# A change to a kernel

A Trainium2 kernel in Tile for eight cores. Each change is traced through the code before it is run; then its result is given, and at the end why.

## The inputs

The reference program's inputs, by name, type and shape, before any split over the cores:

~~~text
L0_attn_x: bfloat16 [8, 512, 128]
L0_ffn_gate_weight: bfloat16 [64, 128]
L0_ffn_e_bias: bfloat16 [64]
L0_ffn_w1: bfloat16 [64, 64, 128]
L0_ffn_w2: bfloat16 [64, 128, 64]
L0_ffn_w3: bfloat16 [64, 64, 128]
L0_ffn_shared_gate: bfloat16 [128, 128]
L0_ffn_shared_up: bfloat16 [128, 128]
L0_ffn_shared_down: bfloat16 [128, 128]
~~~

## The kernel

This version passes the check below.

~~~python
import ml_dtypes
import numpy as np
import concourse.bass as bass
from concourse import mybir
BF = mybir.dt.bfloat16
FP16 = mybir.dt.float16
F32 = mybir.dt.float32
ACT = mybir.ActivationFunctionType
ALU = mybir.AluOpType
AX = mybir.AxisListType
GROUPS = [list(range(8))]
def input_shard_spec():
    a = ("core_a", "core_b", "hbm")
    return {
        "L0_attn_x": (a, None, None),
        "L0_ffn_w1": (a, None, None),
        "L0_ffn_w2": (a, None, None),
        "L0_ffn_w3": (a, None, None),
    }
def kernel(tc, ins, outs):
    nc = tc.nc
    x, gate, ebias = ins["L0_attn_x"], ins["L0_ffn_gate_weight"], ins["L0_ffn_e_bias"]
    w1, w2, w3 = ins["L0_ffn_w1"], ins["L0_ffn_w2"], ins["L0_ffn_w3"]
    sg, su, sd = ins["L0_ffn_shared_gate"], ins["L0_ffn_shared_up"], ins["L0_ffn_shared_down"]
    out = outs[0]
    bf = ml_dtypes.bfloat16
    ident = np.eye(128, dtype=np.float32)
    p = np.arange(128)
    before = (p[:, None] < p[None, :]).astype(np.float32)
    cb_np = np.concatenate([before] * 3 + [before + ident] * 4, axis=1).astype(bf)
    tiny = np.broadcast_to(-(np.arange(64) + 1) * 1e-20, (128, 64)).astype(np.float32)
    hmask = (p[:, None] // 8 == np.arange(16)[None, :]).astype(np.float32)
    ca_np = np.concatenate([ident.astype(bf), hmask.view(bf), hmask.astype(bf)], axis=1)
    cf_np = np.concatenate([tiny, ident], axis=1).astype(np.float32)
    lt_np = -(np.arange(9)[None, :] < np.arange(8)[:, None]).astype(np.float32)
    lt_np[:, 8] = 128.5
    ca_d = nc.inline_tensor(ca_np, name="ca_tab")
    cb_d = nc.inline_tensor(cb_np, name="cb_tab")
    cf_d = nc.inline_tensor(cf_np, name="cf_tab")
    lt_d = nc.inline_tensor(lt_np, name="lt_tab")
    wk_d = [nc.dram_tensor(f"wk_dram{t}", [2, 32, 256], BF) for t in range(2)]
    xh_d = nc.dram_tensor("xh_dram", [16, 512, 8], BF)
    from contextlib import ExitStack
    BANK = 2048
    with ExitStack() as es:
        cp = es.enter_context(tc.sbuf_pool(name="const", bufs=1))
        wp = es.enter_context(tc.sbuf_pool(name="work", bufs=2))
        fb = es.enter_context(tc.sbuf_pool(name="fb", bufs=1))
        pp = es.enter_context(tc.psum_pool(name="pp", bufs=1))
        def ptile(shape, dt, tag, bank, bufs=1):
            return pp.tile(shape, dt, name=tag, tag=tag, offset=bank * BANK, bufs=bufs)
        def rt(shape, dt=F32):
            return ptile(shape, dt, f"rt{flip[0]}", 7 - flip[0])
        flip = [0]
        nmh = cp.tile([128, 1], F32, name="nmh")
        nc.gpsimd.memset(nmh[:], -0.5)
        euler = cp.tile([128, 1], F32, name="euler")
        nc.gpsimd.memset(euler[:], float(np.e))
        zero = cp.tile([128, 512], BF, name="zero")
        nc.vector.memset(zero[:], 0.0)
        def warm(n, width=512):
            pz = ptile([128, 512], F32, "po", 6)
            for _ in range(n):
                nc.tensor.matmul(pz[:, 0:width], zero[:, 0:128], zero[:, 0:width], start=True, stop=True)
        ones = cp.tile([128, 1], BF, name="ones")
        nc.gpsimd.memset(ones[:], 1.0)
        mean_w = cp.tile([128, 1], BF, name="mean_w")
        nc.gpsimd.memset(mean_w[:], 1.0 / 512)
        xm = cp.tile([128, 4, 16, 128], BF, name="xm")
        nc.vector.memset(xm[:, 0, 8:16], 0.0)
        nc.vector.memset(xm[:, 1], 0.0)
        nc.gpsimd.memset(xm[:, 2:4], 0.0)
        warm(5)
        ca = cp.tile([128, 176], BF, name="ca")
        nc.scalar.dma_start(out=ca[:], in_=ca_d[:, :])
        x_sb = cp.tile([128, 4, 128], BF, name="x_sb")
        nc.sync.dma_start(out=x_sb[:], in_=x[0].rearrange("(p k) d -> p k d", k=4))
        cf = cp.tile([128, 192], F32, name="cf")
        nc.sync.dma_start(out=cf[:], in_=cf_d[:, :])
        idb = ca[:, 0:128]
        hmb = ca[:, 160:176]
        hm = ca[:, 128:160].bitcast(F32)
        tiny_t, idf = cf[:, 0:64], cf[:, 64:192]
        graw = cp.tile([64, 128], BF, name="graw")
        nc.sync.dma_start(out=graw[:], in_=gate[:, :])
        w13raw = cp.tile([128, 2, 4, 128], BF, name="w13raw")
        w2raw = cp.tile([128, 8, 64], BF, name="w2raw")
        nc.sync.dma_start(out=w13raw[:, 0], in_=w1.rearrange("e f h -> (e f) h").rearrange("(q p) h -> p q h", p=128))
        nc.sync.dma_start(out=w13raw[:, 1], in_=w3.rearrange("e f h -> (e f) h").rearrange("(q p) h -> p q h", p=128))
        nc.sync.dma_start(out=w2raw[:], in_=w2.rearrange("e h f -> h e f"))
        xT = cp.tile([128, 512], BF, name="xT")
        pts2 = [ptile([128, 256], BF, "tt", 4, 2) for _ in range(2)]
        for k in range(4):
            nc.tensor.transpose(pts2[k // 2][:, (k % 2) * 128 : (k % 2 + 1) * 128], x_sb[:, k], idb)
        pmu = rt([128, 1])
        for k in range(4):
            nc.tensor.matmul(pmu[:], x_sb[:, k], mean_w[:], start=(k == 0), stop=(k == 3))
        nc.vector.tensor_copy(xT[:, 0:256], pts2[0][:])
        nc.scalar.copy(xT[:, 256:512], pts2[1][:])
        wbc = cp.tile([128, 2, 32, 256], BF, name="wbc")
        spare = wbc[:].rearrange("p t j c -> p (t j c)").rearrange("p (a b) -> p a b", b=512)
        xsq = spare[:, 31]
        def mask(eng, s, h):
            eng.tensor_scalar(xm[:, s, h], xT[:, s * 128 : (s + 1) * 128], hm[:, h : h + 1], None, ALU.mult)
        for h in list(range(8, 16)) + list(range(8)):
            s0 = 0 if h >= 8 else 1
            nc.sync.dma_start(
                out=xm[8 * h : 8 * h + 8, s0:4, h],
                in_=xT[8 * h : 8 * h + 8, s0 * 128 : 512].rearrange("p (s t) -> p s t", t=128),
            )
        eb_b = cp.tile([128, 64], BF, name="eb_b")
        nc.sync.dma_start(out=eb_b[:], in_=ebias[:].unsqueeze(0).broadcast_to([128, 64]))
        sraw = cp.tile([128, 3, 128], BF, name="sraw")
        nc.sync.dma_start(out=sraw[:, 0], in_=sg[:, :])
        nc.sync.dma_start(out=sraw[:, 1], in_=su[:, :])
        nc.sync.dma_start(out=sraw[:, 2], in_=sd[:, :])
        cb = cp.tile([128, 896], BF, name="cb")
        nc.sync.dma_start(out=cb[:], in_=cb_d[:, 0:896])
        ust = cb[:, 0:896]
        pid = nc.sync.partition_id()
        lt = cp.tile([64, 9], F32, name="lt")
        nc.sync.dma_start(out=lt[:], in_=lt_d[bass.ds(pid, 1), :].broadcast_to([64, 9]))
        for h in range(2):
            mask(nc.vector, 0, h)
        warm(1)
        musum = cp.tile([128, 1], F32, name="musum")
        muf = cp.tile([128, 16], F32, name="muf")
        mub = cp.tile([128, 2, 16], BF, name="mub")
        nc.scalar.copy(musum[:], pmu[:])
        nc.vector.tensor_scalar(muf[:], hm, musum[:], None, ALU.mult)
        nc.vector.tensor_copy(mub[:, 0], muf[:])
        nc.vector.tensor_tensor(mub[:, 1], muf[:], mub[:, 0], ALU.subtract)
        mu2 = cp.tile([128, 16], BF, name="mu2")
        nc.gpsimd.tensor_tensor(mu2[:], mub[:, 0], mub[:, 0], ALU.mult)
        nc.gpsimd.tensor_tensor(xsq, xT[:], xT[:], ALU.mult)
        for h in range(2, 8):
            mask(nc.vector, 0, h)
        scr = spare[:, 24:30].bitcast(F32).rearrange("p (c a) b -> p c (a b)", a=2)
        sco, prd, slow = scr[:, 0], scr[:, 1], scr[:, 2].rearrange("p (s d) -> p s d", s=4)
        bad = cp.tile([128, 64], BF, name="bad")
        badr = cp.tile([128, 1], BF, name="badr")
        c156 = cp.tile([128, 128], BF, name="c156")
        nc.gpsimd.memset(c156[:], 156.0)
        flag = cp.tile([128, 1], mybir.dt.int32, name="flag")
        nc.gpsimd.memset(slow, 0.0)
        mone = cp.tile([128, 1], F32, name="mone")
        nc.gpsimd.memset(mone[:], -1.0)
        def range_check(pnrm):
            for k in range(4):
                nc.tensor.matmul(pnrm[:, k], xsq[:, k * 128 : (k + 1) * 128], hmb, start=True, stop=False)
                nc.tensor.matmul(pnrm[:, k], c156[:], mu2[:], start=False, stop=True)
            nc.vector.tensor_scalar(bad[:], pnrm[:].rearrange("p k h -> p (k h)"), 75.0, 0.0, ALU.is_gt, ALU.add, accum_out=badr[:])
        def range_flag():
            pf = b7[0][:, 128:129]
            nc.tensor.matmul(pf, c156[:], badr[:], start=True, stop=True)
            nc.vector.tensor_copy(flag[:], pf)
        def slow_attention():
            rv = nc.gpsimd.value_load(flag[0:1, 0:1], min_val=0, max_val=156 * 128 * 64)
            with tc.If(rv > 0):
                g = nc.gpsimd
                kb = spare[:, 0:8].rearrange("p a (b d) -> p (a b) d", d=8)
                kc = spare[:, 8:24].bitcast(F32).rearrange("p (d a) b -> p d (a b)", a=2)
                def tree(v, n, op):
                    while n > 1:
                        n //= 2
                        if op == ALU.add:
                            g.tensor_tensor(v[..., 0:n], v[..., 0:n], v[..., n : 2 * n], ALU.add)
                        else:
                            g.tensor_tensor(v[..., 0:n], v[..., 0:n], v[..., n : 2 * n], ALU.subtract)
                            g.tensor_scalar(v[..., 0:n], v[..., 0:n], 0.0, None, ALU.max)
                            g.tensor_tensor(v[..., 0:n], v[..., 0:n], v[..., n : 2 * n], ALU.add)
                g.dma_start(out=xh_d.rearrange("h (k p) d -> p k h d", p=128)[:, 0], in_=x_sb[:, 0].rearrange("p (h d) -> p h d", d=8))
                for k in range(1, 4):
                    g.dma_start(out=xh_d.rearrange("h (k p) d -> p k h d", p=128)[:, k], in_=x_sb[:, k].rearrange("p (h d) -> p h d", d=8))
                for h in range(16):
                    g.dma_start(out=kb, in_=xh_d[h : h + 1].broadcast_to([128, 512, 8]))
                    km = fb.tile([128, 8], F32, name="km")
                    g.tensor_copy(kc, kb.rearrange("p k d -> p d k"))
                    tree(kc, 512, ALU.add)
                    g.tensor_scalar(km[:], kc[:, :, 0], 1.0 / 512, None, ALU.mult)
                    g.tensor_tensor(kc, kb.rearrange("p k d -> p d k"), km[:].unsqueeze(2).broadcast_to([128, 8, 512]), ALU.subtract)
                    q = fb.tile([128, 8], F32, name="q")
                    o8 = fb.tile([128, 8], F32, name="o8")
                    for s in range(4):
                        g.tensor_tensor(q[:], x_sb[:, s, h * 8 : h * 8 + 8], km[:], ALU.subtract)
                        g.tensor_scalar(sco, kc[:, 0], q[:, 0:1], None, ALU.mult)
                        for d in range(1, 8):
                            g.tensor_scalar(prd, kc[:, d], q[:, d : d + 1], None, ALU.mult)
                            g.tensor_tensor(sco, sco, prd, ALU.add)
                        g.tensor_copy(prd, sco)
                        tree(prd, 512, ALU.max)
                        g.tensor_scalar(sco, sco, prd[:, 0:1], -87.0, ALU.subtract, ALU.max)
                        g.tensor_tensor(sco, euler[:].broadcast_to([128, 512]), sco, ALU.pow)
                        for d in range(8):
                            g.tensor_tensor(prd, sco, kb[:, :, d], ALU.mult)
                            tree(prd, 512, ALU.add)
                            g.tensor_copy(o8[:, d : d + 1], prd[:, 0:1])
                        tree(sco, 512, ALU.add)
                        g.tensor_tensor(sco[:, 0:1], sco[:, 0:1], mone[:], ALU.pow)
                        g.tensor_scalar(slow[:, s, h * 8 : h * 8 + 8], o8[:], sco[:, 0:1], None, ALU.mult)
        V = cp.tile([128, 64, 9], FP16, name="V")
        ck = cp.tile([128, 64], F32, name="ck")
        PE = {mybir.EngineType.PE}
        b6, b7 = [], []
        def prep_values():
            b7.append(rt([128, 512]))
            pkey = b7[0][:, 0:64].rearrange("p (k h) -> p k h", k=4)
            for k in range(4):
                for c in range(2):
                    nc.tensor.matmul(pkey[:, k], xT[:, k * 128 : (k + 1) * 128], mub[:, c], start=(c == 0), stop=(c == 1))
            transposed_w(0)
            nc.scalar.activation(ck[:], pkey[:].rearrange("p k h -> p (k h)"), ACT.Exp, scale=-1.0)
        def transposed_w(m):
            if m == 0:
                b6.append(ptile([128, 2, 512], BF, "rt1", 6))
            for q in range(4):
                nc.tensor.transpose(b6[0][:, m, q * 128 : (q + 1) * 128], w13raw[:, m, q], idb)
            nc.vector.tensor_copy(wmine[:, m], b6[0][:, m])
        def prep_more_values():
            transposed_w(1)
            pnrm = ptile([128, 4, 16], F32, "tt", 4, 2)
            range_check(pnrm)
            nc.vector.tensor_copy(V[:, :, 8], ck[:])
            nc.vector.tensor_tensor(
                V[:, :, 0:8],
                x_sb[:].rearrange("p k (h d) -> p (k h) d", d=8),
                ck[:].unsqueeze(2).broadcast_to([128, 64, 8]),
                ALU.mult,
            )
        wmine = cp.tile([128, 3, 512], BF, name="wmine")
        wall = cp.tile([128, 8, 3, 512], BF, name="wall")
        sT = cp.tile([128, 3, 128], BF, name="sT")
        gT = cp.tile([128, 64], F32, name="gT")
        ebp = cp.tile([128, 64], F32, name="ebp")
        def prep_weights():
            ptw = b7[0][:, 256:512].bitcast(BF)
            for q in range(4):
                src = w2raw[:].rearrange("p e f -> p (e f)")[:, q * 128 : (q + 1) * 128]
                nc.tensor.transpose(ptw[:, q * 128 : (q + 1) * 128], src, idb)
                if q == 1:
                    yield
            yield
            nc.vector.tensor_copy(wmine[:, 2], ptw[:])
            yield
            with tc.collective(replica_groups=GROUPS, shared_outs=[wall[:]], sems=1) as cc:
                (recv,) = cc.sems
                cc.remote_dma_broadcast_einops(
                    wall[:].rearrange("p r m f -> p r (m f)"),
                    wmine[:].rearrange("p m f -> p (m f)"),
                    remote_sem=recv,
                    repeat="R p f -> S p R f",
                )
                yield
                yield from prep_shared()
                cc.wait_inc(recv, 16, acquire=[wall[:]])
            yield
        def prep_shared():
            b6.append(ptile([128, 512], F32, "rt1", 6))
            pts = b6[1][:, 256:512].bitcast(BF)
            for m in range(3):
                nc.tensor.transpose(pts[:, m * 128 : (m + 1) * 128], sraw[:, m], idb)
            nc.tensor.transpose(pts[:, 384:448], graw[:], idb[0:64, 0:64])
            yield
            nc.vector.tensor_copy(gT[:], pts[:, 384:448])
            nc.vector.tensor_scalar(ebp[:], eb_b[:], 0.5, None, ALU.add)
            yield
            nc.vector.tensor_copy(sT[:], pts[:, 0:384].rearrange("p (a b) -> p a b", a=3))
            yield
        x1 = cp.tile([128, 4, 128], F32, name="x1")
        x1T = cp.tile([128, 512], BF, name="x1T")
        Msel = cp.tile([128, 4, 64], BF, name="Msel")
        wTs = cp.tile([64, 512], F32, name="wTs")
        estash = cp.tile([128, 6, 16, 128], BF, name="estash")
        stash_ix = {(1, 0): 0, (2, 0): 1, (3, 0): 2, (2, 1): 3, (3, 1): 4, (3, 2): 5}
        def ln_stats(src):
            st = wp.tile([128, 6], F32, name="st")
            nc.vector.bn_stats(st[:], src)
            return ln_rest(st)
        def ln_rest(st):
            mv = wp.tile([128, 2], F32, name="mv", bufs=3)
            nc.vector.bn_aggr(mv[:], st[:])
            ve = wp.tile([128, 1], F32, name="ve")
            rs = wp.tile([128, 1], F32, name="rs", bufs=3)
            nc.gpsimd.tensor_scalar(ve[:], mv[:, 1:2], 1.0, 1e-5, ALU.mult, ALU.add)
            nc.gpsimd.tensor_tensor(rs[:], ve[:], nmh[:], ALU.pow)
            return mv, rs
        def layernorm(dst, src):
            mv, rs = ln_stats(src)
            nc.vector.tensor_scalar(dst, src, mv[:, 0:1], rs[:], ALU.subtract, ALU.mult)
        units = [(s_, h0, nh) for s_, nh in ((0, 2), (1, 2), (2, 4), (3, 8)) for h0 in range(0, 16, nh)]
        def scores(s, h0, nh):
            nk = 4 - s
            w = nh * 128
            if (s, h0) == (0, 0):
                spans = [(0, 2, ptile([128, 512], F32, "gu0", 0)), (2, 4, ptile([128, 512], F32, "gu1", 1))]
            else:
                spans = [(0, nk, ptile([128, 1024], F32, "S", 0, 2))]
            es_t = wp.tile([128, 1024], BF, name="es_t", bufs=5)
            for j0, j1, ps in spans:
                for jj in range(j0, j1):
                    for c in range(0, w, 512):
                        c1 = min(w, c + 512)
                        nc.tensor.matmul(
                            ps[:, (jj - j0) * w + c : (jj - j0) * w + c1],
                            xT[:, (s + jj) * 128 : (s + jj + 1) * 128],
                            xm[:, s, h0 : h0 + nh].rearrange("p h t -> p (h t)")[:, c:c1],
                            start=True,
                            stop=True,
                        )
                nc.scalar.activation(es_t[:, j0 * w : j1 * w], ps[:, 0 : (j1 - j0) * w], ACT.Exp)
            return es_t
        def keep_transposed(s, h0, nh, es_t):
            nk = 4 - s
            if nk == 1:
                return
            ptt = ptile([128, nk - 1, nh, 128], BF, "tt", 4, 2)
            for jj in range(1, nk):
                for i in range(nh):
                    nc.tensor.transpose(ptt[:, jj - 1, i], es_t[:, (jj * nh + i) * 128 : (jj * nh + i + 1) * 128], idb)
            i0 = stash_ix[(s + 1, s)]
            nc.vector.tensor_copy(estash[:, i0 : i0 + nk - 1, h0 : h0 + nh], ptt[:])
        def pv(s, h0, nh, es_t, po, i0=0, i1=None):
            for i in range(i0, i1 or nh):
                h = h0 + i
                for j in range(4):
                    lhs = (
                        es_t[:, ((j - s) * nh + i) * 128 : ((j - s) * nh + i + 1) * 128]
                        if j >= s
                        else estash[:, stash_ix[(s, j)], h]
                    )
                    nc.tensor.matmul(po[:, h], lhs, V[:, j * 16 + h], start=(j == 0), stop=(j == 3))
        def route(s, po):
            rc = wp.tile([128, 16], F32, name="rc")
            nc.vector.reciprocal(rc[:], po[:, :, 8])
            yield None
            att = wp.tile([128, 128], F32, name="att")
            nc.vector.tensor_tensor(
                att[:].rearrange("p (h d) -> p h d", d=8),
                po[:, :, 0:8],
                rc[:].unsqueeze(2).broadcast_to([128, 16, 8]),
                ALU.mult,
            )
            yield None
            nc.vector.copy_predicated(att[:], flag[:].broadcast_to([128, 128]), slow[:, s])
            yield 0
            ys = wp.tile([128, 128], F32, name="ys", bufs=3)
            nc.vector.tensor_tensor(ys[:], att[:], x_sb[:, s], ALU.add)
            yield None
            st = wp.tile([128, 6], F32, name="st")
            nc.vector.bn_stats(st[:], ys[:])
            yield None
            mv, rs = ln_rest(st)
            yield 1
            nc.vector.tensor_scalar(x1[:, s], ys[:], mv[:, 0:1], rs[:], ALU.subtract, ALU.mult)
            yield 2
            p1 = ptile([128, 128], F32, "gu1", 1) if s == 1 else b6[1][:, 0:128] if s == 0 else rt([128, 128])
            nc.tensor.transpose(p1[:], x1[:, s], idf)
            yield 3
            x1Tf = wp.tile([128, 128], F32, name="x1Tf")
            if s == 1:
                nc.vector.tensor_copy(x1T[:, 128:256], p1[:])
                nc.vector.tensor_copy(x1Tf[:], p1[:])
            else:
                nc.scalar.copy(x1Tf[:], p1[:])
            if s == 0:
                nc.scalar.copy(x1T[:, 0:128], p1[:])
            yield 4
            pl = ptile([128, 64], F32, "gu3", 3) if s == 1 else b6[1][:, 128:192] if s == 0 else rt([128, 64])
            nc.tensor.matmul(pl[:], x1Tf[:], gT[:], start=True, stop=True)
            th = wp.tile([128, 64], F32, name="th", bufs=4)
            nc.scalar.activation(th[:], pl[:], ACT.Tanh, scale=0.5)
            yield 5
            sc = wp.tile([128, 64], F32, name="sc", bufs=4)
            nc.gpsimd.tensor_scalar(sc[:], th[:], 0.5, 0.5, ALU.mult, ALU.add)
            sfc = wp.tile([128, 64], F32, name="sfc", bufs=3)
            nc.vector.scalar_tensor_tensor(sfc[:], th[:], 0.5, ebp[:], ALU.mult, ALU.add)
            yield None
            m8 = wp.tile([128, 8, 8], F32, name="m8")
            for gidx in range(8):
                nc.vector.max(m8[:, gidx], sfc[:, gidx * 8 : (gidx + 1) * 8])
                yield None
            gs = wp.tile([128, 8], F32, name="gs")
            nc.vector.tensor_tensor(gs[:], m8[:, :, 0], m8[:, :, 1], ALU.add)
            yield None
            gm = wp.tile([128, 8], F32, name="gm")
            nc.vector.max(gm[:], gs[:])
            yield 6
            tmp = wp.tile([128, 64], F32, name="tmp", bufs=4)
            nc.vector.scalar_tensor_tensor(
                tmp[:].rearrange("p (a b) -> p a b", b=8),
                gs[:].unsqueeze(2).broadcast_to([128, 8, 8]),
                gm[:, 3:4],
                sfc[:].rearrange("p (a b) -> p a b", b=8),
                ALU.is_ge,
                ALU.mult,
            )
            yield None
            nc.vector.tensor_tensor(tmp[:], tmp[:], tiny_t, ALU.add)
            yield None
            t8 = wp.tile([128, 8], F32, name="t8", bufs=4)
            nc.vector.max(t8[:], tmp[:])
            yield None
            nc.vector.tensor_scalar(Msel[:, s], tmp[:], t8[:, 7:8], None, ALU.is_ge)
            yield 7
            wu = wp.tile([128, 64], F32, name="wu", bufs=4)
            den = wp.tile([128, 1], F32, name="den", bufs=4)
            nc.vector.scalar_tensor_tensor(wu[:], tmp[:], t8[:, 7:8], sc[:], ALU.is_ge, ALU.mult, accum_out=den[:])
            yield None
            nc.vector.tensor_scalar(den[:], den[:], 1e-20, 0.4, ALU.add, ALU.mult)
            yield None
            nc.vector.reciprocal(den[:], den[:])
            yield None
            (nc.gpsimd if s == 0 else nc.vector).tensor_scalar(wu[:], wu[:], den[:], None, ALU.mult)
            yield 8
            if s < 2:
                pwt[s] = rt([64, 2 * s + 1, 128])
            pw = pwt[0][:, 0] if s == 0 else pwt[1][:, s - 1]
            nc.tensor.transpose(pw, wu[:], idf)
            if s >= 2:
                nc.gpsimd.tensor_copy(x1T[:, s * 128 : (s + 1) * 128], x1Tf[:])
            yield 9
            if s < 2:
                nc.scalar.copy(wTs[:, s * 128 : (s + 1) * 128], pw)
            elif s == 3:
                nc.vector.tensor_copy(wTs[:, 256:512], pwt[1][:, 1:3].rearrange("p a b -> p (a b)"))
            yield 10
        def seq(order):
            for b in map(int, order.replace(" ", "")):
                flip[0] = 1 if b in (0, 3) and done[b] < 7 else 0
                got = next(R[b])
                if got is not None:
                    done[b] = got
        done = {}
        pwt = {}
        prs = cp.tile([128, 17, 2, 512], BF, name="prs")
        def wtile(j, m):
            return sT[:, m] if j == 32 else wall[:, j // 4, m, (j % 4) * 128 : (j % 4 + 1) * 128]
        ffn_units = [(q, t) for t in range(2) for q in range(17)]
        gu = {}
        def ffn_mm(k, fill=0):
            q, t = ffn_units[k]
            tok = slice(256 * t, 256 * t + 256)
            n = 2 if q < 16 else 1
            pair = []
            for m in range(2):
                bank = (4 + k % 2 if k < 15 else 4 + (k - 13) % 3 if k < 27 else 4 + (k + 1) % 2) if m == 0 else k % 4 if k < 26 else (k - 26) % 3
                pm = ptile([128, 2, 256], F32, f"gu{bank}", bank)
                for _ in range(fill * m):
                    nc.tensor.matmul(pm[:].rearrange("p a b -> p (a b)"), zero[:, 0:128], zero[:], start=True, stop=True)
                for i in range(n):
                    nc.tensor.matmul(pm[:, i], wtile(2 * q + i, m), x1T[:, tok], start=True, stop=True)
                pair.append(pm)
            gu[k] = pair
        halves = {}
        def ffn_silu(k):
            n = 2 if ffn_units[k][0] < 16 else 1
            sl = wp.tile([128, 2, 256], BF, name="sl", bufs=10)
            nc.scalar.activation(sl[:, 0:n], gu[k][0][:, 0:n], ACT.Silu)
            halves[k] = sl
        def ffn_up(k, kind):
            n = 2 if ffn_units[k][0] < 16 else 1
            pu = gu.pop(k)[1]
            if kind != "D":
                ub = wp.tile([128, 2, 256], BF, name="ub", bufs=8)
                nc.scalar.copy(ub[:, 0:n], pu[:, 0:n])
                pu = ub
            halves[k] = halves[k], pu, kind
        def ffn_act(k, kind):
            ffn_silu(k)
            ffn_up(k, kind)
        def ffn_mul(k):
            q, t = ffn_units[k]
            n = 2 if q < 16 else 1
            sl, pu, kind = halves.pop(k)
            (nc.gpsimd if kind == "P" else nc.vector).tensor_tensor(
                prs[:, q, 0:n, 256 * t : 256 * t + 256], pu[:, 0:n], sl[:, 0:n], ALU.mult
            )
        call = cp.tile([64, 9, 1], F32, name="call")
        nc.gpsimd.memset(call[:, 8], 1.0)
        warm_act = cp.tile([128, 1], F32, name="warm_act")
        pws = prep_weights()
        R = {}
        plan = {
            8: "000", 9: "000", 11: "0", 12: "00", 13: "0", 14: "00000", 15: "00000", 16: "101010", 17: "10101",
            18: "1", 20: "11",
        }
        mixed = {mybir.EngineType.PE, mybir.EngineType.Activation, mybir.EngineType.DVE, mybir.EngineType.Pool}
        with tc.manual_schedule(engines=mixed):
            ets = {0: scores(*units[0])}
            ets[1] = scores(*units[1])
            prep_values()
            po = {}
            for n in range(21):
                if n == 5:
                    slow_attention()
                if n + 2 < len(units):
                    ets[n + 2] = scores(*units[n + 2])
                if n == 0:
                    prep_more_values()
                if n < len(units):
                    keep_transposed(*units[n], ets[n])
                if n < 2:
                    next(pws)
                if n > 0:
                    u = units[n - 1]
                    if u[1] == 0:
                        flip[0] = u[0] % 2
                        po[u[0]] = ptile([128, 16, 9], F32, f"po{flip[0]}", 6 + flip[0])
                    pv(*u, ets.pop(n - 1), po[u[0]])
                    if n == 1:
                        range_flag()
                    for _ in range({2: 1, 9: 1, 12: 2, 15: 1, 20: 1}.get(n, 0)):
                        next(pws)
                    if units[n][0] != u[0]:
                        R[u[0]], done[u[0]] = route(u[0], po[u[0]]), -1
                seq(plan.get(n, ""))
            def cumsum(s):
                nc.tensor.matmul(pc[:], Msel[:, s], ust[:, 384 - 128 * s : 896 - 128 * s], start=(s == 0), stop=(s == 3))
            def mm(*ks):
                for k in ks:
                    ffn_mm(k)
            flip[0] = 1
            po[3] = ptile([128, 16, 9], F32, "po1", 7)
            R[3], done[3] = route(3, po[3]), -1
            A, M = ffn_act, ffn_mul
            nc.scalar.activation(warm_act[:], nmh[:], ACT.Silu)
            et = ets.pop(20)
            pv(*units[20], et, po[3], 0, 4)
            mm(0)
            seq("1")
            pv(*units[20], et, po[3], 4, 8)
            mm(1)
            pv(*units[21], ets.pop(21), po[3])
            seq("20202020 1 2121")
            A(0, "D")
            M(0)
            seq("3131313")
            mm(2)
            A(1, "P")
            M(1)
            seq("2")
            mm(3)
            mm(4)
            seq("2")
            A(2, "P")
            ffn_silu(3)
            seq("2")
            ffn_up(3, "P")
            mm(5)
            seq("2")
            seq("0")
            ffn_silu(4)
            seq("0")
            seq("313 11111 3 1 2")
            seq("3")
            seq("3")
            ffn_up(4, "P")
            mm(6)
            seq("3")
            pc = ptile([64, 512], F32, "po", 6)
            cumsum(0)
            M(2)
            M(3)
            A(5, "P")
            seq("21212222 22 22 3 2323323323 33")
            mm(7)
            cumsum(1)
            A(6, "C")
            M(4)
            seq("31313131 33")
            mm(8)
            cumsum(2)
            A(7, "P")
            mm(9)
            A(8, "P")
            pn = ptile([64, 1], F32, "rt0", 7)
            for s in range(4):
                nc.tensor.matmul(pn[:], Msel[:, s], ones[:], start=(s == 0), stop=(s == 3))
            cmine = cp.tile([64, 1], F32, name="cmine")
            M(6)
            nc.vector.tensor_copy(cmine[:], pn[:])
            M(5)
            with tc.collective(replica_groups=GROUPS, shared_outs=[call[:, 0:8]], sems=1) as cc:
                (recv,) = cc.sems
                cc.remote_dma_broadcast_einops(call[:, 0:8], cmine[:], remote_sem=recv, repeat="R p f -> S p R f")
                M(7)
                seq("23232323")
                mm(10)
                seq("1")
                cumsum(3)
                A(9, "P")
                seq("1")
                mm(11)
                seq("23")
                M(8)
                M(9)
                A(10, "D")
                cc.wait_inc(recv, 16, acquire=[call[:, 0:8]])
            cl = cp.tile([64, 9], F32, name="cl")
            thr = cp.tile([64, 1], F32, name="thr")
            nc.vector.scalar_tensor_tensor(
                cl[:], call[:].rearrange("p r f -> p (r f)"), 1.0, lt[:], ALU.mult, ALU.mult, accum_out=thr[:]
            )
            wk = cp.tile([64, 512], BF, name="wk")
            for t in range(2):
                tok = slice(256 * t, 256 * t + 256)
                if t == 1:
                    M(10)
                    seq("23")
                nc.vector.scalar_tensor_tensor(wk[:, tok], pc[:, tok], thr[:], wTs[:, tok], ALU.is_le, ALU.mult)
                nc.sync.dma_start(out=wk_d[t].rearrange("h j c -> j h c"), in_=wk[:, tok])
            for t in range(2):
                for q0, q1 in ((0, 2), (2, 5), (5, 8), (8, 12), (12, 16)):
                    nc.sync.dma_start(
                        out=wbc[:, t, 2 * q0 : 2 * q1],
                        in_=wk_d[t][:, 2 * q0 : 2 * q1].unsqueeze(1).broadcast_to([2, 64, 2 * (q1 - q0), 256]),
                    )
            fin = cp.tile([128, 4, 128], BF, name="fin")
            every = cp.tile([128, 2, 8, 2, 128], BF, name="every")
            def weigh(q, t, pool):
                tok = slice(256 * t, 256 * t + 256)
                (nc.gpsimd if pool else nc.vector).tensor_tensor(
                    prs[:, q, :, tok], prs[:, q, :, tok], wbc[:, t, 2 * q : 2 * q + 2], ALU.mult
                )
            def open_acc(blocks, bank):
                acc = ptile([128, len(blocks), 128], F32, f"pacc{bank}", bank)
                for n, b in enumerate(blocks):
                    nc.tensor.matmul(acc[:, n], x1T[:, 128 * b : 128 * b + 128], idb, start=(n == 0), stop=False, skip_group_check=True)
                return acc
            def ffn_out(q, t, blocks, acc, last=False):
                for i in range(2 if q < 16 else 1):
                    for n, s in enumerate(blocks):
                        lhs = prs[:, q, i, 256 * t + s * 128 : 256 * t + (s + 1) * 128]
                        nc.tensor.matmul(acc[:, n], lhs, wtile(2 * q + i, 2), start=False, stop=last, skip_group_check=True)
            def finish(acc, blocks):
                k = len(blocks)
                mv2 = wp.tile([128, 2, 2], F32, name="mv2")
                st2 = wp.tile([128, 2, 6], F32, name="st2")
                for i in range(k):
                    nc.vector.bn_stats(st2[:, i], acc[:, i])
                for i in range(k):
                    nc.vector.bn_aggr(mv2[:, i], st2[:, i])
                rs2 = wp.tile([128, 2], F32, name="rs2")
                if k == 1:
                    nc.scalar.activation(rs2[:, 0:1], mv2[:, 0, 1:2], ACT.Sqrt, bias=eps[:])
                else:
                    nc.gpsimd.tensor_scalar(rs2[:], mv2[:, :, 1], 1.0, 1e-5, ALU.mult, ALU.add)
                    nc.gpsimd.tensor_scalar(nb2[:], mv2[:, :, 0], -1.0, None, ALU.mult)
                    nc.gpsimd.tensor_tensor(rs2[:], rs2[:], nmh[:].broadcast_to([128, 2]), ALU.pow)
                    nc.gpsimd.tensor_tensor(nb2[:], nb2[:], rs2[:], ALU.mult)
                return acc, blocks, mv2, rs2
            def normalise(part):
                acc, blocks, mv2, rs2 = part
                if len(blocks) == 1:
                    nc.vector.reciprocal(rs2[:, 0:1], rs2[:, 0:1])
                for i, b in enumerate(blocks):
                    if len(blocks) == 2:
                        nc.scalar.activation(fin[:, b], acc[:, i], ACT.Identity, bias=nb2[:, i : i + 1], scale=rs2[:, i : i + 1])
                        continue
                    nc.vector.tensor_scalar(fin[:, b], acc[:, i], mv2[:, i, 0:1], rs2[:, i : i + 1], ALU.subtract, ALU.mult)
            def send(cc, b0, n, sem):
                cc.remote_dma_broadcast_einops(
                    every[:, b0 // 2, :, b0 % 2 : b0 % 2 + n].rearrange("p r b d -> p r (b d)"),
                    fin[:, b0 : b0 + n].rearrange("p b d -> p (b d)"),
                    remote_sem=sem,
                    repeat="R p f -> S p R f",
                )
            def store(t, eng):
                eng.dma_start(
                    out=out.rearrange("r (p k) d -> p r k d", k=4)[:, :, 2 * t : 2 * t + 2], in_=every[:, t]
                )
            nb2 = cp.tile([128, 2], F32, name="nb2")
            eps = cp.tile([128, 1], F32, name="eps")
            nc.gpsimd.memset(eps[:], 1e-5)
            jobs = [(q, t) for t in range(2) for q in range(16)]
            accs = {}
            made = [0]
            due, ready3 = [], []
            clock = {True: 0.0, False: 0.0}
            left = {0: 16, 2: 16}
            def job(pool):
                if made[0] < 30:
                    q, t = jobs[made[0]]
                    weigh(q, t, pool)
                    clock[pool] = max(clock[pool], clock[False] - 0.4, 0.39 * made[0] + 0.2) + (1.11 if pool else 0.34)
                    made[0] += 1
                    due.append((clock[pool], q, t))
            def outs(upto, most=99, upto3=None):
                due.sort()
                while due and due[0][0] <= upto and most > 0:
                    most -= 1
                    at, q, t = due.pop(0)
                    if t == 0:
                        if 0 not in accs:
                            accs[0] = open_acc((0, 1), 7)
                            ffn_out(16, 0, (0, 1), accs[0])
                        left[0] -= 1
                        ffn_out(q, 0, (0, 1), accs[0], left[0] == 0)
                    else:
                        if 2 not in accs:
                            accs[2] = open_acc((2,), 6)
                            accs[3] = open_acc((3,), 3)
                        left[2] -= 1
                        ffn_out(q, 1, (0,), accs[2])
                        ready3.append((at, q))
                while ready3 and ready3[0][0] <= (upto if upto3 is None else upto3):
                    ffn_out(ready3.pop(0)[1], 1, (1,), accs[3])
            start = 19
            part = None
            wait = 0
            kinds = "PDDDDPD" + "DCDCDCCCCCCCCCCC"
            with ExitStack() as late:
                def advance():
                    nonlocal part, wait, cc
                    if part is not None and wait == 0:
                        normalise(part)
                        cc = late.enter_context(tc.collective(replica_groups=GROUPS, shared_outs=[every[:, 0]], sems=1))
                        send(cc, 0, 2, cc.sems[0])
                        part, wait = None, -1
                    if wait > 0:
                        wait -= 1
                    if part is None and wait == 0 and left[0] == 0:
                        part, wait = finish(accs[0], (0, 1)), 3
                for k in range(11, 34):
                    u = k - start
                    if k + 1 < 34:
                        mm(k + 1)
                    A(k, kinds[k - 11])
                    M(k)
                    if u >= 0:
                        clock[False] += 0.34 if kinds[k - 11] == "C" else 0.6
                        if (u % 3 != 2 or u > 7) and made[0] < 23:
                            job(True)
                        job(False)
                        if u % 3 == 2:
                            job(False)
                        if u > 1:
                            outs(clock[False] - 0.7, 2 if u == 2 or u > 5 else 1)
                    advance()
                while wait >= 0 and left[0] == 0:
                    advance()
                nc.scalar.activation(warm_act[:], eps[:], ACT.Sqrt)
                shared = [True]
                def add_shared():
                    if 2 in accs and shared.pop():
                        ffn_out(16, 1, (0,), accs[2])
                        ffn_out(16, 1, (1,), accs[3])
                    shared.append(False)
                while made[0] < 30:
                    job(False)
                    outs(clock[False] - 0.7)
                    advance()
                    add_shared()
                for n in range(2):
                    for q in (14, 15):
                        tok = slice(256 + 128 * n, 384 + 128 * n)
                        nc.vector.tensor_tensor(
                            prs[:, q, :, tok], prs[:, q, :, tok], wbc[:, 1, 2 * q : 2 * q + 2, 128 * n : 128 * n + 128], ALU.mult
                        )
                add_shared()
                while wait >= 0:
                    outs(1e9, 2, clock[False] - 1)
                    advance()
                outs(1e9, 99, -1)
                for q in (14, 15):
                    ffn_out(q, 1, (0,), accs[2])
                outs(1e9)
                for q in (14, 15):
                    ffn_out(q, 1, (1,), accs[3])
                cc.wait_inc(cc.sems[0], 16, acquire=[every[:, 0]])
            with tc.collective(replica_groups=GROUPS, shared_outs=[every[:, 1]], sems=1) as cc:
                st2 = [wp.tile([128, 6], F32, name=f"st_{b}") for b in (2, 3)]
                mv2 = [wp.tile([128, 2], F32, name=f"mv_{b}") for b in (2, 3)]
                rs2 = [wp.tile([128, 1], F32, name=f"rs_{b}") for b in (2, 3)]
                for i in range(2):
                    nc.vector.bn_stats(st2[i][:], accs[2 + i][:, 0])
                    if i == 0:
                        nc.vector.bn_aggr(mv2[0][:], st2[0][:])
                        nc.scalar.activation(rs2[0][:], mv2[0][:, 1:2], ACT.Sqrt, bias=eps[:])
                nc.vector.reciprocal(rs2[0][:], rs2[0][:])
                nc.vector.bn_aggr(mv2[1][:], st2[1][:])
                nc.scalar.activation(rs2[1][:], mv2[1][:, 1:2], ACT.Sqrt, bias=eps[:])
                for i in range(2):
                    if i == 1:
                        nc.vector.reciprocal(rs2[1][:], rs2[1][:])
                    nc.vector.tensor_scalar(
                        fin[:, 2 + i], accs[2 + i][:, 0], mv2[i][:, 0:1], rs2[i][:], ALU.subtract, ALU.mult
                    )
                    send(cc, 2 + i, 1, cc.sems[0])
                nc.scalar.copy(warm_act[:], fin[:, 3, 0:1])
                store(0, nc.scalar)
                cc.wait_inc(cc.sems[0], 32, acquire=[every[:, 1]])
            store(1, nc.sync)
~~~

## The check

Each version is built for the chip and then run in the instruction-level simulator with its race detector on. The run must end, and the outputs must be finite and agree with the reference within bounds. A version can fail by a data race, a semaphore race, a deadlock, NaN or inf, wrong values, a read of memory that it has not written, or a refusal by the build. The simulator fills memory that was never written with NaN and refuses most reads of bytes that still belong to an earlier tile. Tile gives a tile its slot at its first write; tiles of one tag take their slots in the order in which the code first writes them, while other ready work may be reordered; a deadlock over slots is found when the kernel is built. The race detector takes semaphore waits and drains, with what follows from them, as order. Queue order serves between TensorE's matmuls and transposes, except in the row-tile case below; on another engine it does not order a compute instruction's write after an earlier compute instruction's read, whatever the distance. It also counts as data races, when nothing orders them, two engines on one PSUM bank and 32-partition quadrant, reads included; two matmuls from different row tiles of one tiling mode into one bank and quadrant; and two Pool instructions in which different Q7 cores both read or both write the same 16 partitions, the cores being counted from each operand's start partition. A wait on an engine's compute instruction covers its earlier compute instructions. Most reads of SBUF or PSUM bytes last written under another tensor's name are refused, padding included.

## Change 1, to the kernel above

~~~diff
--- before.py
+++ after.py
@@ -481,7 +481,7 @@
         pws = prep_weights()
         R = {}
         plan = {
-            8: "000", 9: "000", 11: "0", 12: "00", 13: "0", 14: "00000", 15: "00000", 16: "101010", 17: "10101",
+            8: "000", 9: "00", 10: "00", 12: "0", 13: "00", 14: "0000", 15: "00000", 16: "101010", 17: "10101",
             18: "1", 20: "11",
         }
         mixed = {mybir.EngineType.PE, mybir.EngineType.Activation, mybir.EngineType.DVE, mybir.EngineType.Pool}
~~~

### Trace

1. The diff has one hunk, the dictionary `plan`, which sets how often block 0's generator `R[0]` is advanced.
   - Key 9: "000" becomes "00".
   - Key 10: new, "00".
   - Key 11: "0" is removed.
   - Key 12: "00" becomes "0".
   - Key 13: "0" becomes "00".
   - Key 14: "00000" becomes "0000".
   - No shape, tag or semaphore is edited. What moves is the issue point of `route(0)`'s work on `b6[1]` (bank 6), `pwt[0]` (`rt0`, bank 7) and `wTs`.

2. Does `R[0]` exist at its first advance? Units 0 to 7 are s=0. At n=8, `u` is units[7] and units[8][0] is 1, so `R[0]` is created just before `seq("000")`. That closes.

3. The yields of `route(0)`, numbered:
   - 1 `rc`, 2 `att`, 3 `copy_predicated`, 4 `ys`, 5 `bn_stats`, 6 `ln_rest`, 7 `x1`.
   - 8 transpose into `p1`, 9 copies of `p1`, 10 `pl` and `th`, 11 `sfc`.
   - 12 to 19 the eight `max`, 20 `gs`, 21 `gm`, 22 and 23 `tmp`, 24 `t8`, 25 `Msel`.
   - 26 `wu`, 27 and 28 `den`, 29 scaling of `wu`, 30 transpose into `pw`, 31 after `nc.scalar.copy(wTs[:, s * 128 : (s + 1) * 128], pw)`.
   - The copy therefore runs only on the 31st `next`.

4. Is `b6[1]` present at step 8? `next(pws)` runs at n=0, 1, 2, 9, then twice at n=12. The fifth call enters `prep_shared`, allocates `b6[1]` and transposes `sraw` and `graw`. The sixth writes `gT` and `ebp`. These come before `seq(plan.get(n))` in the same trip. New trips: n=8 gives steps 1–3, n=9 gives 4–5, n=10 gives 6–7, n=12 gives 8. Step 8 thus finds `b6[1]`, and step 10 at n=13 finds `gT`.

5. Does bank 6 turn over cleanly? `po[0]` is last read at step 2 (n=8), before `b6[1]` is first written at n=12. `po[2]` takes bank 6 at n=17. `b6[1]`'s readers in `route(0)` are steps 9 and 10, at n=13, and the `sT` copy is the seventh `next(pws)`, at n=15. All precede `po[2]`, so no slot cycle arises there. PE and DVE both touch `b6[1]`'s bank around n=12, but it is one tile and Tile inserts the waits.

6. Does the total of advances stay the same? Zeros in the old plan: 3+3+1+2+1+5+5 = 20 through n=15. New: 3+2+2+1+2+4+5 = 19. Key 16, "101010", adds 3, and key 17, "10101", adds 2. After the loop "20202020" adds 4, and two `seq("0")` add 2. No other `seq` string has a 0: "313 11111 3 1 2", the long "2121..." string, "31313131 33" and the "23" strings hold none. Old total: 20+3+2+4+2 = 31. New total: 30.

7. What follows from 30? After "20202020" the new version stands at 28. The first later `seq("0")` runs step 29 and the second runs step 30, which allocates `pwt[0]` and transposes `wu` into `pw`. The body after `yield 9` never runs. `pwt[0]` has no reader, so its slot can still be released after the transpose; no deadlock follows for `pwt[1]`.

8. Who else writes `wTs[:, 0:128]`? Block 1 writes 128:256 through the same `nc.scalar.copy`. Block 3 writes 256:512 with `nc.vector.tensor_copy(wTs[:, 256:512], ...)`. Block 2 writes nothing. No memset covers `wTs`, and it is a tile of `cp` with bufs=1. Columns 0 to 127 stay unwritten.

9. Who reads them? At t=0, `nc.vector.scalar_tensor_tensor(wk[:, tok], pc[:, tok], thr[:], wTs[:, tok], ALU.is_le, ALU.mult)` uses `tok` = 0:256. It reads 128 fp32 columns on 64 partitions that nothing wrote. The fill there is NaN, and zero times NaN would carry it into `wk`, `wk_d` and `wbc` as well.

10. The remaining order was looked at: `Msel[:, 0]` (step 25) falls within "20202020" (steps 25–28), before `cumsum(0)`. Nothing earlier than the `wTs` read shows a fault. The missing 31st advance is certain on every schedule. The forecast is a refused read of unwritten `wTs` bytes; the same bytes showing up as NaN is the lesser alternative label.

Verdict before the run: it reads memory that it has not written, or goes out of bounds (chance of passing: 3 in 100).

### Result

The version read memory that it had not written, or went out of bounds.

~~~text
concourse.bass_interp.WorkerFailure: Worker process crashed during simulation: 1 (exit code 1), 2 (exit code 1), 3 (exit code 1), 4 (exit code 1), 5 (exit code 1), 6 (exit code 1), 7 (exit code 1)
Worker 1 raised RuntimeError: Attempt to read data for sbuf tensor wTs_220 (id: 43) accessed memory that's partially uninitialized
(The other workers' errors are in this exception's `raised`, and on stderr.)
~~~

## Why change 1 failed

Another version passed the same check. Against the failing version:

~~~diff
--- before.py
+++ after.py
@@ -358,8 +358,8 @@
             yield 3
             x1Tf = wp.tile([128, 128], F32, name="x1Tf")
             if s == 1:
+                nc.vector.tensor_copy(x1Tf[:], p1[:])
                 nc.vector.tensor_copy(x1T[:, 128:256], p1[:])
-                nc.vector.tensor_copy(x1Tf[:], p1[:])
             else:
                 nc.scalar.copy(x1Tf[:], p1[:])
             if s == 0:
@@ -481,7 +481,7 @@
         pws = prep_weights()
         R = {}
         plan = {
-            8: "000", 9: "00", 10: "00", 12: "0", 13: "00", 14: "0000", 15: "00000", 16: "101010", 17: "10101",
+            8: "000", 9: "000", 11: "0", 13: "00", 14: "000", 15: "00000", 16: "0010100", 17: "1010101",
             18: "1", 20: "11",
         }
         mixed = {mybir.EngineType.PE, mybir.EngineType.Activation, mybir.EngineType.DVE, mybir.EngineType.Pool}
@@ -526,8 +526,8 @@
             nc.scalar.activation(warm_act[:], nmh[:], ACT.Silu)
             et = ets.pop(20)
             pv(*units[20], et, po[3], 0, 4)
+            seq("1")
             mm(0)
-            seq("1")
             pv(*units[20], et, po[3], 4, 8)
             mm(1)
             pv(*units[21], ets.pop(21), po[3])
@@ -544,24 +544,25 @@
             seq("2")
             A(2, "P")
             ffn_silu(3)
+            ffn_silu(4)
             seq("2")
             ffn_up(3, "P")
             mm(5)
             seq("2")
-            seq("0")
-            ffn_silu(4)
-            seq("0")
+            mm(6)
+            ffn_up(4, "P")
             seq("313 11111 3 1 2")
             seq("3")
             seq("3")
-            ffn_up(4, "P")
-            mm(6)
+            ffn_silu(5)
+            seq("0")
+            seq("0")
             seq("3")
             pc = ptile([64, 512], F32, "po", 6)
             cumsum(0)
             M(2)
             M(3)
-            A(5, "P")
+            ffn_up(5, "P")
             seq("21212222 22 22 3 2323323323 33")
             mm(7)
             cumsum(1)
~~~

The rule that decides the case is in the code: `route(s, po)` runs its body in slices, one per `next(R[b])`, and the copy after `yield 9` runs only on the 31st call.

Counting the `0`s served to `R[0]`, the original `plan` gives 20 up to key 15, then 3 and 2 from keys 16 and 17, with 6 more in later `seq` strings: 31. The change gives 3+2+2+1+2+4+5 = 19, so 19+3+2+6 = 30. The 30th call transposes `wu` into `pw`; `nc.scalar.copy(wTs[:, s * 128 : (s + 1) * 128], pw)` for s=0 is never emitted. The build does not complain, because a generator left unfinished is legal Python.

Block 1 fills columns 128:256 and block 3 fills 256:512, so columns 0:128 of `wTs` have no writer. The `scalar_tensor_tensor` that makes `wk[:, tok]` at t=0 reads 0:256, half of it unwritten, hence "partially uninitialized" on `wTs_220`. The message names the tensor, and no other line of the kernel reads it.

The repaired `plan` holds 3+3+1+2+3+5+5+3 = 25 zeros; with the 6 later ones, 31. The copy is emitted again: a cure. A chip would be harmed (not run): block 0's routing weights would be read from leftover SBUF bytes.

The trace in hindsight. The forecast was right. Steps 6 and 7 decided it, with the yield list of step 3: 30 advances against 31 needed. Rechecked against the code: 31 yields up to the copy, 20 and 19 zeros through key 15, 28 after "20202020", and `b6[1]` allocated by the fifth `next(pws)` at n=12. Step 10 left refusal or NaN open; the message settles it as a refused read of `wTs`. Step 7's view that the reader-less `pwt[0]` causes no deadlock is borne out, since the program was built and simulated. No step rested on unprinted lines.

To carry over. When a change redistributes the advances of a hand-driven generator, count its yields and the total `next` calls from every schedule string; one call short silently drops the last slice, here the only write to part of a buffer.
